# A change to a kernel

A Trainium2 kernel in raw Bass. Each change is traced through the code before it is run; then its result is given, and at the end why.

## The inputs

The reference program's inputs, by name, type and shape:

~~~text
x: float32 [64, 64, 128]
ctx_1024: float32 [64, 64, 128]
L0_xattn_Wq: float32 [64, 64]
L0_xattn_bq: float32 [64]
L0_xattn_Wk: float32 [64, 64]
L0_xattn_bk: float32 [64]
L0_xattn_Wv: float32 [64, 64]
L0_xattn_bv: float32 [64]
L0_xattn_Wo: float32 [64, 64]
L0_xattn_bo: float32 [64]
L0_ffn_Wq: float32 [128, 128]
L0_ffn_Wk: float32 [128, 128]
L0_ffn_Wv: float32 [128, 128]
L0_ffn_Wo: float32 [128, 128]
L0_ffn_Wff: float32 [128, 128]
L1_xattn_Wq: float32 [128, 128]
L1_xattn_bq: float32 [128]
L1_xattn_Wk: float32 [128, 128]
L1_xattn_bk: float32 [128]
L1_xattn_Wv: float32 [128, 128]
L1_xattn_bv: float32 [128]
L1_xattn_Wo: float32 [128, 128]
L1_xattn_bo: float32 [128]
L1_ffn_gate_w: float32 [8, 128]
L1_ffn_w1: float32 [8, 128, 352]
L1_ffn_w2: float32 [8, 352, 128]
L1_ffn_w3: float32 [8, 128, 352]
L2_xattn_Wq: float32 [128, 512]
L2_xattn_Wk: float32 [128, 512]
L2_xattn_Wv: float32 [128, 512]
L2_xattn_Wo: float32 [512, 128]
L2_xattn_bo: float32 [128]
L2_ffn_Wr: float32 [128, 8]
L2_ffn_br: float32 [8]
L2_ffn_W1: float32 [8, 128, 512]
L2_ffn_b1: float32 [8, 512]
L2_ffn_W2: float32 [8, 512, 128]
L2_ffn_b2: float32 [8, 128]
L3_xattn_Wq1: float32 [128, 128]
L3_xattn_Wk1: float32 [128, 128]
L3_xattn_Wv1: float32 [128, 128]
L3_xattn_Wq2: float32 [128, 128]
L3_xattn_Wk2: float32 [128, 128]
L3_xattn_Wv2: float32 [128, 128]
L3_xattn_fc1_w: float32 [128, 128]
L3_xattn_fc1_b: float32 [128]
L3_xattn_fc2_w: float32 [128, 128]
L3_xattn_fc2_b: float32 [128]
L3_xattn_ln1_g: float32 [128]
L3_xattn_ln1_b: float32 [128]
L3_xattn_ln2_g: float32 [128]
L3_xattn_ln2_b: float32 [128]
L3_xattn_ln3_g: float32 [128]
L3_xattn_ln3_b: float32 [128]
L3_ffn_W_r: float32 [128, 128]
L3_ffn_W_k: float32 [128, 128]
L3_ffn_W_v: float32 [128, 128]
L3_ffn_mu_r: float32 [128]
L3_ffn_mu_k: float32 [128]
~~~

## The kernel

This version passes the check below. Parts that the changes do not touch are left out, as marked.

~~~python
from contextlib import ExitStack
import numpy as np
import concourse.bass as bass
from concourse import mybir
F32 = mybir.dt.float32
BF16 = mybir.dt.bfloat16
U32 = mybir.dt.uint32
I32 = mybir.dt.int32
ALU = mybir.AluOpType
ACT = mybir.ActivationFunctionType
AX = mybir.AxisListType.X
P = 128
B, T, D = 64, 64, 128
NT = B // 2
NTOK = B * T
E = 8
# ... lines 17 to 19 left out
NEG = -1e30
CHUNK = 256
# ... lines 22 to 29 left out
def pipeline(eng, n, steps, straight=False, period=2):
# ... lines 31 to 35 left out
        for lag, fn in steps:
# ... lines 37 to 47 left out
def done(eng, sem, u, per=1):
    eng.wait_ge(sem, per * u + per)
def free(eng, sem, u, bufs=2, per=1):
    if isinstance(u, int) and u < bufs:
        return
    eng.wait_ge(sem, per * u + (per - per * bufs))
def landed(eng, sems, u, p):
    eng.wait_ge(sems[p], 8 * u + (16 - 8 * p))
def pack_layout():
    cols = {}
    at = 0
    for name, n in PACK:
        cols[name] = (at, n)
        at += n
    return cols, at
PACK = [
# ... lines 64 to 73 stand in the diff
    ("f2_wr", 8), ("f2_br", 8),
    ("a3_wq1", 128), ("a3_wk1", 128), ("a3_wv1", 128), ("a3_wq2", 128), ("a3_wk2", 128),
    ("a3_wv2", 128), ("a3_fc1", 128), ("a3_fc2", 128), ("a3_b1", 1), ("a3_b2", 128),
    ("a3_g1", 128), ("a3_c1", 128), ("a3_g2", 128), ("a3_c2", 128), ("a3_g3", 128), ("a3_c3", 128),
    ("f3_wr", 128), ("f3_wk", 128), ("f3_wv", 128), ("f3_mr", 1), ("f3_mk", 1),
]
COLS, PACKW = pack_layout()
# ... lines 81 to 83 left out
HEADS = 16
GH = 8
class Net:
    def __init__(self, nc, dram, W, X):
        self.nc, self.dram, self.W, self.X = nc, dram, W, X
        self.stale, self.current = [], []
    def w(self, name, lo=0, hi=None):
        at, n = COLS[name]
        return self.W[:, at + lo:at + (n if hi is None else hi)]
def opener(net, ctx, stage):
    nc = net.nc
    net.stale, net.current = net.current, []
    def sb(name, shape, dt=F32):
        return ctx.enter_context(nc.sbuf_tensor(f"{stage}_{name}", shape, dt))
    def ps(name, shape, dt=F32):
        return ctx.enter_context(nc.psum_tensor(f"{stage}_{name}", shape, dt))
    def sem(name):
        net.current.append(ctx.enter_context(nc.semaphore(f"{stage}_{name}")))
        return net.current[-1]
    return sb, ps, sem
def clear_stale(net, sp):
    for sem in net.stale:
        sp.sem_clear(sem)
class Bank:
    def __init__(self, n, uses):
        self.n, self.uses, self.order = n, uses, list(uses)
    def take(self, pe, name, u):
        at = self.order.index(name)
        lag = self.uses[name][0]
        before = [(m, u + lag - self.uses[m][0] - (k >= at)) for k, m in enumerate(self.order)]
        if isinstance(u, int):
            for m, v in before:
                v = min(v, self.n - 1)
                if v >= 0:
                    self.reader_done(pe, m, v)
        else:
            self.reader_done(pe, *before[at - 1])
    def reader_done(self, pe, m, u):
        _, sem, per, nth = self.uses[m]
        pe.wait_ge(sem, per * u + nth)
class LayerNorm:
    def __init__(self, net, sb, sem, xn, xn_used, ready=None):
# ... lines 126 to 130 left out
        self.half = sb("ln_half", [P, 2])
# ... lines 132 to 136 left out
        self.s_xn = sem("xn")
    def setup(self, pool):
        self.net.nc.gpsimd.memset(self.half[:, 0:1], -0.5).then_inc(self.s_half, 1)
        self.net.nc.gpsimd.memset(self.half[:, 1:2], LN_EPS).then_inc(self.s_half, 1)
        pool.wait_ge(self.s_half, 2)
    def vector_stats(self, dve, u, p):
        nc = self.net.nc
        if self.ready:
            done(dve, self.ready, u)
        free(dve, self.s_moments, u)
        if not isinstance(u, int):
            self.moments_waits(dve, u - 1)
        nc.vector.bn_stats(self.stats[:, p, :], self.net.X[:, u, :]).then_inc(self.s_stats, 1)
# ... lines 150 to 153 left out
    def vector_moments(self, dve, u, p):
        if isinstance(u, int):
            self.moments_waits(dve, u)
        self.net.nc.vector.bn_aggr(self.moments[:, p, :], self.stats[:, p, :]).then_inc(self.s_moments, 1)
    def pool_rstd(self, pool, u, p):
        nc = self.net.nc
        done(pool, self.s_moments, u)
        free(pool, self.s_xn, u)
        nc.gpsimd.tensor_tensor(self.rstd[:, p, 0:1], self.moments[:, p, 1:2], self.half[:, 1:2],
                                ALU.add).then_inc(self.s_vareps, 1)
        done(pool, self.s_vareps, u)
        nc.gpsimd.tensor_tensor(self.rstd[:, p, 1:2], self.rstd[:, p, 0:1], self.half[:, 0:1],
                                ALU.pow).then_inc(self.s_rstd, 1)
    def vector_apply(self, dve, u, p):
        done(dve, self.s_moments, u)
        done(dve, self.s_rstd, u)
        free(dve, self.xn_used, u)
        self.net.nc.vector.tensor_scalar(self.xn[:, p, :], self.net.X[:, u, :], self.moments[:, p, 0:1],
                                         self.rstd[:, p, 1:2], ALU.subtract, ALU.mult
                                         ).then_inc(self.s_xn, 1)
# ... lines 174 to 176 left out
        _, _, sem = opener(net, ctx, "load")
        s_first, s_zero = sem("weights"), sem("zero")
# ... lines 179 to 203 left out
def attention0_stage(net):
    nc, X, w = net.nc, net.X, net.w
    SCALE = 8 ** -0.5
    SG, HG, DEEP = 4, 4, 8
    with ExitStack() as ctx:
        sb, ps, sem = opener(net, ctx, "a0")
        xn = sb("xn", [P, 2, D])
        cK = sb("cK", [P, 2, D])
        cV = sb("cV", [P, 2, D])
# ... lines 213 to 219 left out
        mx = sb("mx", [P, 2, SG, HG])
# ... lines 221 to 225 left out
        identb = sb("identb", [P, P], BF16)
        rden = sb("rden", [P, D])
        zT = sb("zT", [P, 2, D])
        S = ps("S", [P, 2, 512])
# ... lines 230 to 232 left out
        pO = ps("pO", [P, 512])
        pY = ps("pY", [P, 512])
        pV, pM = pVM[:, 0:128], pVM[:, 256:320].bitcast(BF16)
        s_cK = [sem("cK_even"), sem("cK_odd")]
        s_cV = [sem("cV_even"), sem("cV_odd")]
        s_ones, s_qb, s_qb2, s_tb = sem("ones"), sem("qbias"), sem("qbias2"), sem("tables")
        s_wb, s_ob = sem("wo_bias"), sem("out_bias")
        s_proj, s_v, s_vs = sem("proj"), sem("v"), sem("v_out")
        s_cos, s_sin, s_rot, s_qk, s_msk = sem("cos"), sem("sin"), sem("rot"), sem("qk"), sem("masked")
        s_S, s_mx, s_split = sem("scores"), sem("max"), sem("split")
        s_mt, s_mts, s_ST, s_exp = sem("max_t"), sem("max_t_out"), sem("scores_t"), sem("exp")
        s_o, s_rd, s_zn, s_y, s_x = sem("o"), sem("rden"), sem("zn"), sem("y"), sem("x")
        ln = LayerNorm(net, sb, sem, xn, s_proj)
# ... lines 246 to 252 left out
            def load_for(tile, sems, reader):
                def fn(u, p):
                    free(sp, reader, u)
                    sp.dma_start(tile[:, p % 2, :], net.dram["ctx"][2 * u:2 * u + 2] if isinstance(u, int)
                                 else net.dram["ctx"][bass.ds(2 * u, 2)]).then_inc(sems[p % 2], 16)
                return fn
# ... lines 259 to 303 left out
            nc.vector.tensor_copy(identb[:, :], w("ident")).then_inc(s_tb, 1)
# ... lines 305 to 322 left out
                def fn(u, p):
                    dve.wait_ge(s_S, 2 * u + half + 1)
                    free(dve, s_split, u, per=5)
                    nc.vector.tensor_reduce(mx[:, p % 2, 2 * half:2 * half + 2],
                                            S[:, :, :].rearrange("p g (h k) -> p g h k", k=D), AX, ALU.max
                                            ).then_inc(s_mx, 1)
# ... lines 329 to 358 left out
            def exps(nth):
                def fn(u, p):
                    half = 1 - nth
                    act.wait_ge(s_ST, 2 * u + nth + 1)
                    free(act, s_o, u)
                    nc.scalar.activation(PT[:, p % 2, 2 * half:2 * half + 2].rearrange("p g h k -> p g (h k)"),
                                         ST[:, :, :], ACT.Exp, scale=SCALE).then_inc(s_exp, 1)
                return fn
# ... lines 367 to 453 left out
def key_attention0_stage(net):
    nc, X, w = net.nc, net.X, net.w
    SCALE = D ** -0.5
    SG, HG, RING, DEPTH = 4, 4, 8, 6
    with ExitStack() as ctx:
        sb, ps, sem = opener(net, ctx, "f0")
        xn = sb("xn", [P, 2, D])
        xT = sb("xT", [P, 2, P])
        qkv = sb("qkv", [P, RING, 3, P])
        spread = sb("spread", [P, 2, 2, HG, T])
        Pr = sb("Pr", [P, DEPTH, HEADS, T])
        mx = sb("mx", [P, 2, HEADS])
# ... lines 466 to 471 left out
        S = ps("S", [P, 2, 2, 512])
        pA = ps("pA", [P, 512])
        pZ = ps("pZ", [P, 2, 512])
        pY = ps("pY", [P, 512])
        s_zero = sem("zero")
        s_xt, s_xts, s_proj, s_qkv = sem("xt"), sem("xt_out"), sem("proj"), sem("qkv")
        s_spread = sem("spread")
        s_S, s_mx, s_sub, s_exp, s_sum = sem("scores"), sem("max"), sem("sub"), sem("exp"), sem("sum")
        s_rd, s_vs, s_z, s_zt, s_y = sem("rden"), sem("v_out"), sem("z"), sem("zt"), sem("y")
        s_sq, s_wz, s_wzs = sem("squares"), sem("wowff"), sem("wowff_out")
        ln = LayerNorm(net, sb, sem, xn, s_xt)
# ... lines 483 to 547 left out
            def exps(u, p):
                done(act, s_sub, u, per=2)
                nc.scalar.activation(Pr[:, u % DEPTH], Pr[:, u % DEPTH], ACT.Exp, scale=SCALE).then_inc(s_exp, 1)
# ... lines 551 to 563 left out
        def _(pe):
# ... lines 565 to 569 left out
                nc.tensor.transpose(pA[:, 384:512], xn[:, p, :], w("ident")).then_inc(s_xt, 1)
            def project(u, p):
# ... lines 572 to 577 left out
            def scores(half):
                def fn(u, p):
# ... lines 580 to 583 left out
                    for b in range(2):
                        for r in range(2):
                            at = 64 * r + 32 * half
                            rows = slice(at, at + 32)
# ... lines 588 to 593 left out
            def product_v(u, p):
                done(pe, s_vs, u)
                free(pe, s_zt, u, bufs=1)
                for j in range(HG):
                    for g in range(SG):
                        for b in range(2):
                            rows = slice(64 * b, 64 * b + 64)
                            i = nc.tensor.matmul(pZ[32 * g:32 * g + 32, b, 0:T], V[rows, p, g, 32 * j:32 * j + 32],
                                                 Pr[rows, u % DEPTH, HG * g + j, :], start=j == 0, stop=j == HG - 1)
                i.then_inc(s_z, 1)
            def output(u, p):
                done(pe, s_zt, u)
                free(pe, s_sq, u, bufs=1, per=2)
                nc.tensor.matmul(pY[:, 0:256], zT[:, p, :], wow[:, :], start=True, stop=True).then_inc(s_y, 1)
            pe.wait_ge(s_wzs, 2)
            pipeline(pe, NT, [(5, scores(0)), (3, project), (11, output), (5, scores(1)), (2, transpose_x), (9, product_v)],
                     straight=True)
def norm_gelu_stage(net):
    nc, X, Y = net.nc, net.X, net.Y
    PART = NT // 4
    with ExitStack() as ctx:
        sb, ps, sem = opener(net, ctx, "n0")
# ... lines 616 to 618 left out
        s_sq, s_ss, s_rt, s_v, s_m, s_g, s_x = [sem(n) for n in (
# ... lines 620 to 627 left out
        def _(pool):
            for k in range(4):
                pool.wait_ge(s_ss, k)
                nc.gpsimd.tensor_tensor(sq[:, :, :], part(Y, k), part(Y, k), ALU.mult).then_inc(s_sq, 1)
        @block.vector
        def _(dve):
# ... lines 634 to 638 left out
            nc.vector.tensor_scalar(root[:, 0], root[:, 0], L2_EPS, None, ALU.max).then_inc(s_v, 1)
            dve.wait_ge(s_v, 1)
            nc.vector.reciprocal(inv[:, 0], root[:, 0]).then_inc(s_v, 1)
            dve.wait_ge(s_v, 2)
            nc.vector.tensor_tensor(root[:, 1], root[:, 1], inv[:, 0], ALU.mult).then_inc(s_v, 1)
            dve.wait_ge(s_v, 3)
            nc.vector.tensor_scalar(root[:, 1], root[:, 1], L2_EPS, None, ALU.max).then_inc(s_v, 1)
            dve.wait_ge(s_v, 4)
            nc.vector.reciprocal(inv[:, 1], root[:, 1]).then_inc(s_v, 1)
            dve.wait_ge(s_v, 5)
            nc.vector.tensor_tensor(inv[:, 0], inv[:, 0], inv[:, 1], ALU.mult).then_inc(s_v, 1)
            dve.wait_ge(s_v, 6)
            for k in range(4):
                f = inv[:, 0, PART * k:PART * k + PART].unsqueeze(2).broadcast_to([P, PART, D])
                nc.vector.tensor_tensor(part(Y, k), part(Y, k), f, ALU.mult).then_inc(s_m, 1)
            for k in range(4):
                dve.wait_ge(s_g, k + 1)
                nc.vector.tensor_tensor(part(X, k), part(X, k), part(Y, k), ALU.add).then_inc(s_x, 1)
# ... lines 657 to 659 left out
            nc.scalar.activation(root[:, :, :], net.norms[:, :, :], ACT.Sqrt).then_inc(s_rt, 1)
            for k in range(4):
                act.wait_ge(s_m, k + 1)
                nc.scalar.activation(part(Y, k), part(Y, k), ACT.Gelu).then_inc(s_g, 1)
# ... lines 664 to 699 stand in the diff
        def _(sp):
            clear_stale(net, sp)
            def load_for(tile, sems, reader):
                def fn(u, p):
# ... lines 704 to 742 stand in the diff
                o = pO[:, 0:144].rearrange("p (h c) -> p h c", c=9)
                done(dve, s_o, u)
                nc.vector.reciprocal(rden[:, p], o[:, :, 8:9]).then_inc(s_rd, 1)
                done(dve, s_rd, u)
                free(dve, s_zt, u)
                nc.vector.tensor_tensor(zn[:, p, :].rearrange("p (h c) -> p h c", c=8), o[:, :, 0:8],
                                        rden[:, p].broadcast_to([P, HEADS, 8]), ALU.mult
# ... lines 750 to 786 stand in the diff
                for h in range(2):
                    r = slice(64 * h, 64 * h + 64)
                    i = nc.scalar.activation(
                        V[r, p, :, :, h, 0:8].rearrange("p b j c -> p (b j) c"),
                        pV[r, :].rearrange("p (n c) -> p n c", c=8), ACT.Copy)
                i.then_inc(s_vs, 1)
            def take_pt(g):
                def fn(u, p):
# ... lines 795 to 849 stand in the diff
                landed(pe, s_cV, u, p)
                turnsVZ.take(pe, "v", u)
                wv = w("a1_wv").rearrange("p (j h c) -> p h j c", h=2, c=8)
                for b in range(2):
                    for h in range(2):
                        i = nc.tensor.matmul(pV[64 * h:64 * h + 64, 64 * b:64 * b + 64],
                                             cV[:, p, 64 * b:64 * b + 64], wv[:, h],
                                             start=True, stop=True)
                i.then_inc(s_v, 1)
            def product_v(g):
                def fn(u, p):
                    pe.wait_ge(s_pts, 2 * u + g + 1)
# ... lines 862 to 870 stand in the diff
                    if g == 1:
                        i.then_inc(s_o, 1)
                return fn
            def transpose_z(u, p):
                done(pe, s_zn, u)
                turnsVZ.take(pe, "z", u)
# ... lines 877 to 888 stand in the diff
    with ExitStack() as ctx:
        sb, ps, sem = opener(net, ctx, "a2")
        xn = sb("xn", [P, 2, D])
        xT = sb("xT", [P, 2, P])
        cK = sb("cK", [P, 2, P])
        cV = sb("cV", [P, 2, P])
# ... lines 895 to 897 left out
        Pr = sb("Pr", [P, 2, 512])
        PT = sb("PT", [P, 2, 4, P])
        mx = sb("mx", [P, 2, 8])
# ... lines 901 to 903 left out
        S, pQ, pK, pV, pT, pZ = [ps(n, [P, 512]) for n in ("S", "pQ", "pK", "pV", "pT", "pZ")]
        pO = ps("pO", [P, 2, 512])
        s_ones, s_zero = sem("ones"), sem("zero")
        s_cK = [sem("cK_even"), sem("cK_odd")]
        s_cV = [sem("cV_even"), sem("cV_odd")]
        s_xt, s_xts, s_q, s_qs, s_k, s_ks = [sem(n) for n in ("xt", "xt_out", "q", "q_out", "k", "k_out")]
        s_v, s_vs, s_S, s_mx, s_sub, s_exp = [sem(n) for n in ("v", "v_out", "scores", "max", "sub", "exp")]
        s_pt, s_pts, s_o, s_rd, s_zn = [sem(n) for n in ("pt", "pt_out", "o", "rden", "zn")]
        s_zt, s_zts, s_y, s_add, s_x = [sem(n) for n in ("zt", "zt_out", "y", "bias_added", "x")]
        combine = Combine(net, net.routing, sem)
        ln = LayerNorm(net, sb, sem, xn, s_xt, combine.s_x)
        block = ctx.enter_context(nc.Block())
        @block.sync
        def _(sp):
            clear_stale(net, sp)
            def load_for(tile, sems, reader):
                def fn(u, p):
                    free(sp, reader, u)
                    sp.dma_start(tile[:, p, :], net.dram["ctxT"][u]).then_inc(sems[p], 16)
                return fn
            pipeline(sp, NT, [(1, load_for(cK, s_cK, s_k)), (3, load_for(cV, s_cV, s_v))])
        @block.gpsimd
        def _(pool):
            ln.setup(pool)
            nc.gpsimd.memset(k[:, :, :, :, :], 0.0).then_inc(s_zero, 1)
            nc.gpsimd.memset(V[:, :, :, :, :, :], 0.0).then_inc(s_ones, 1)
            for h in range(2):
                pool.wait_ge(s_ones, h + 1)
                nc.gpsimd.memset(V[64 * h:64 * h + 64, :, :, :, h, 64:65], 1.0).then_inc(s_ones, 1)
            pool.wait_ge(s_ones, 3)
# ... lines 934 to 937 left out
        def _(dve):
            dve.wait_ge(s_zero, 1)
# ... lines 940 to 946 left out
            def softmax(u, p):
                Sh = S[:, :].rearrange("p (h k) -> p h k", k=T)
                done(dve, s_S, u)
                nc.vector.tensor_reduce(mx[:, p, :], Sh, AX, ALU.max).then_inc(s_mx, 1)
                done(dve, s_mx, u)
                free(dve, s_pt, u)
                nc.vector.tensor_tensor(Pr[:, p, :].rearrange("p (h k) -> p h k", k=T), Sh,
                                        mx[:, p, :].unsqueeze(2).broadcast_to([P, 8, T]),
                                        ALU.subtract).then_inc(s_sub, 1)
            def normalise(u, p):
# ... lines 957 to 964 left out
            def residual(u, p):
# ... lines 966 to 974 left out
        def _(act):
            act.wait_ge(s_ones, 3)
            def take_xt(u, p):
# ... lines 978 to 980 left out
            def take_q(u, p):
                done(act, s_q, u)
                free(act, s_S, u)
                nc.scalar.activation(q[:, p].rearrange("p j t -> p (j t)"), pQ[:, :], ACT.Copy
                                     ).then_inc(s_qs, 1)
            def take_v(u, p):
# ... lines 987 to 993 left out
            def exps(u, p):
                done(act, s_sub, u)
                nc.scalar.activation(Pr[:, p, :], Pr[:, p, :], ACT.Exp, scale=SCALE).then_inc(s_exp, 1)
            def take_pt(u, p):
                done(act, s_pt, u)
                free(act, s_o, u)
                nc.scalar.activation(PT[:, p].rearrange("p j t -> p (j t)"), pT[:, :], ACT.Copy
                                     ).then_inc(s_pts, 1)
# ... lines 1002 to 1015 left out
                nc.tensor.transpose(pQ[:, 0:128], xn[:, p, :], w("ident")).then_inc(s_xt, 1)
# ... lines 1017 to 1039 left out
            def scores(u, p):
                done(pe, s_qs, u)
                done(pe, s_ks, u)
                free(pe, s_sub, u, bufs=1)
                for b in range(2):
                    r = slice(64 * b, 64 * b + 64)
                    for j in range(4):
                        i = nc.tensor.matmul(S[r, P * j:P * j + P], q[:, p, j, r], k[:, p, j, :, r],
                                             start=True, stop=True)
                i.then_inc(s_S, 1)
            def transpose_p(u, p):
                done(pe, s_exp, u)
                free(pe, s_pts, u, bufs=1)
                for j in range(4):
                    i = nc.tensor.transpose(pT[:, P * j:P * j + P], Pr[:, p, P * j:P * j + P], w("ident"))
                i.then_inc(s_pt, 1)
# ... lines 1056 to 1070 left out
                    i = nc.tensor.transpose(pZ[:, P * j:P * j + P], zn[:, p, P * j:P * j + P], w("ident"))
# ... lines 1072 to 1085 left out
    def __init__(self, net, sb, sem, name, used=None):
# ... lines 1087 to 1090 left out
        self.half = sb(name + "_half", [P, 2])
# ... lines 1092 to 1110 left out
    def pool_rstd(self, pool, u, p):
        nc = self.net.nc
        done(pool, self.s_moments, u)
        nc.gpsimd.tensor_tensor(self.rstd[:, p, :, 0:1], self.moments[:, p, :, 1:2],
                                self.half[:, 1:2].unsqueeze(1).broadcast_to([P, 2, 1]), ALU.add
                                ).then_inc(self.s_vareps, 1)
        done(pool, self.s_vareps, u)
        nc.gpsimd.tensor_tensor(self.rstd[:, p, :, 1:2], self.rstd[:, p, :, 0:1],
                                self.half[:, 0:1].unsqueeze(1).broadcast_to([P, 2, 1]), ALU.pow
                                ).then_inc(self.s_rstd, 1)
    def vector_apply(self, dve, u, p, src, dsts):
        done(dve, self.s_moments, u)
        done(dve, self.s_rstd, u)
        if self.used is not None:
            free(dve, self.used, u)
        for t in range(2):
            for dst in dsts(t):
                i = self.net.nc.vector.tensor_scalar(dst, src(t), self.moments[:, p, t, 0:1],
                                                     self.rstd[:, p, t, 1:2], ALU.subtract, ALU.mult)
        i.then_inc(self.s_out, 1)
# ... lines 1131 to 1140 left out
    nc, X, Y, R, w = net.nc, net.X, net.Y, net.R, net.w
    SCALE = 8 ** -0.5
    i2 = "2" if cross else "1"
    with ExitStack() as ctx:
        sb, ps, sem = opener(net, ctx, "c3" if cross else "s3")
        xs = sb("xs", [P, 2, 2, D])
        xT = sb("xT", [P, 2, 2 * P])
# ... lines 1148 to 1154 left out
        mx = sb("mx", [P, 2, 2])
        Pr = sb("Pr", [P, 2, 2, P])
# ... lines 1157 to 1159 left out
        pX, pQ, pV, pS = [ps(n, [P, 512]) for n in ("pX", "pQ", "pV", "pS")]
        pL, pT, pO = [ps(n, [P, 512]) for n in ("pL", "pT", "pO")]
        s_zero, s_ones = sem("zero"), sem("ones")
        s_xs, s_xt, s_xts, s_qk, s_qks, s_v, s_vs = [sem(n) for n in (
            "xs", "xt", "xt_out", "qk", "qk_out", "v", "v_out")]
        s_S, s_Se, s_nz, s_L, s_len, s_pad, s_e1, s_e2, s_mx, s_sub, s_exp = [sem(n) for n in (
            "scores", "scores_out", "nonzero", "first_row", "lengths", "pad", "masked", "masked2",
            "max", "sub", "exp")]
        s_pt, s_pts, s_o, s_rd, s_y, s_g, s_b = [sem(n) for n in (
            "pt", "pt_out", "o", "rden", "y", "gain", "bias")]
# ... lines 1170 to 1240 left out
                nc.vector.tensor_tensor(pad[:, p], w("iota64").unsqueeze(1).broadcast_to([P, 2, T]),
                                        ln_[:, p].unsqueeze(2).broadcast_to([P, 2, T]), ALU.is_ge
                                        ).then_inc(s_pad, 1)
# ... lines 1244 to 1292 left out
            def exps(u, p):
                done(act, s_sub, u)
                free(act, s_pt, u)
                for b in range(2):
                    r = slice(64 * b, 64 * b + 64)
                    i = nc.scalar.activation(Pr[r, p, :, r], pad[r, p], ACT.Exp, scale=SCALE)
                i.then_inc(s_exp, 1)
            def take_pt(u, p):
                done(act, s_pt, u)
                free(act, s_o, u)
                nc.scalar.activation(PT[:, p].rearrange("p a t -> p (a t)"), pT[:, 0:2 * P], ACT.Copy
                                     ).then_inc(s_pts, 1)
# ... lines 1305 to 1312 left out
                    i = nc.tensor.transpose(pX[:, P * t:P * t + P], xs[:, p, t], w("ident"))
# ... lines 1314 to 1330 left out
            def scores(u, p):
                done(pe, s_qks, u)
                free(pe, s_Se, u, bufs=1)
                for t in range(2):
                    for b in range(2):
                        c = slice(P * t + T * b, P * t + T * b + T)
                        i = nc.tensor.matmul(pS[T * b:T * b + T, T * t:T * t + T], qk[:, p, 0, c],
                                             qk[:, p, 1, c], start=True, stop=True)
                i.then_inc(s_S, 1)
# ... lines 1340 to 1342 left out
                nc.tensor.matmul(pL[:, 0:2 * T], w("sel0"), nz[:, p].rearrange("p a k -> p (a k)"),
                                 start=True, stop=True).then_inc(s_L, 1)
            def transpose_p(u, p):
                done(pe, s_exp, u)
                free(pe, s_pts, u, bufs=1)
                for t in range(2):
                    i = nc.tensor.transpose(pT[:, P * t:P * t + P], Pr[:, p, t], w("ident"))
                i.then_inc(s_pt, 1)
            def product_v(u, p):
                done(pe, s_pts, u)
                done(pe, s_vs, u)
                free(pe, s_y, u, bufs=1)
                for t in range(2):
                    i = nc.tensor.matmul(pO[:, (D + 1) * t:(D + 1) * (t + 1)], PT[:, p, t], tile_of(V, u, t),
                                         start=True, stop=True)
                i.then_inc(s_o, 1)
# ... lines 1359 to 1361 left out
    nc, X, Y, w = net.nc, net.X, net.Y, net.w
    xs, xT, h, y = sb("xs", [P, 2, 2, D]), sb("xT", [P, 2, 2 * P]), sb("h", [P, 2, 2 * P]), sb("y", [P, 2, 2, D])
    pX, pH, pO = ps("pX", [P, 512]), ps("pH", [P, 512]), ps("pO", [P, 512])
    s_xs, s_xt, s_xts, s_h, s_hs, s_o, s_y1, s_y, s_g, s_b, s_x = [sem(n) for n in (
        "xs", "xt", "xt_out", "h", "h_out", "o", "y1", "y", "gain", "bias", "x")]
# ... lines 1367 to 1408 left out
                i = nc.tensor.transpose(pX[:, P * t:P * t + P], xs[:, p, t], w("ident"))
# ... lines 1410 to 1425 left out
    nc, X, w = net.nc, net.X, net.w
    xs = sb("xs", [P, 2, 2, D])
    xT = sb("xT", [P, 2, 4, T + 1])
# ... lines 1429 to 1432 left out
    pX, pR, pK, pW = [ps(n, [P, 512]) for n in ("pX", "pR", "pK", "pW")]
    s_mu, s_zero, s_xt, s_xts, s_part, s_mix, s_r, s_rs, s_k, s_k1, s_k2, s_w, s_o, s_x = [
        sem(n) for n in ("mu", "zero", "xt", "xt_out", "part", "mix", "r", "r_out", "k", "k1", "k2",
                         "w", "o", "x")]
# ... lines 1437 to 1545 left out
class Routing:
    def __init__(self, net, first):
        nc, ctx = net.nc, net.ctx
        name = "r1" if first else "r2"
        def sb(n, shape, dt=F32):
            return ctx.enter_context(nc.sbuf_tensor(f"{name}_{n}", shape, dt))
# ... lines 1552 to 1618 left out
def route_stage(net, rt):
# ... lines 1620 to 1623 left out
    with ExitStack() as ctx:
        sb, ps, sem = opener(net, ctx, "t1" if first else "t2")
        L = rt.logits
# ... lines 1627 to 1769 left out
def experts_stage(net, rt):
# ... lines 1771 to 1779 left out
    NSL = CHUNK // P
# ... lines 1781 to 1909 left out
class Combine:
# ... lines 1911 to 1927 left out
    def add_weighted(self, dve, u):
        net, v = self.net, self.net.nc.vector
        rows = (pair(net.Y, u), pair(net.R, u))
# ... lines 1931 to 1940 left out
    def add(self, pool, u):
        net = self.net
        self.arrive(pool, u)
        x, rows = net.X[:, u, :], (net.Y[:, u, :], net.R[:, u, :])
# ... lines 1945 to 1977 left out
def build(nc, dram):
    with ExitStack() as ctx:
        W = ctx.enter_context(nc.sbuf_tensor("W", [P, PACKW], F32))
        X = ctx.enter_context(nc.sbuf_tensor("X", [P, NT, D], F32))
# ... lines 1982 to 1985 left out
        net.Y = ctx.enter_context(nc.sbuf_tensor("Y", [P, NT, D], F32))
        net.R = ctx.enter_context(nc.sbuf_tensor("R", [P, NT, D], F32))
# ... lines 1988 to 1995 left out
def constants():
    p = np.arange(P)
    one = np.float32
# ... lines 1999 to 2007 left out
    ang = np.arange(D, dtype=one)[None, :] * theta[d % 2][:, None]
    rotates = (d < 4)[:, None]
    c["cos"] = np.where(rotates, np.cos(ang), 1).astype(one)
    c["sin"] = np.where(rotates, np.where((d < 2)[:, None], -np.sin(ang), np.sin(ang)), 0).astype(one)
    c["tri"] = (p[:, None] < p[None, :]).astype(one)
    c["sel0"] = (p[:, None] == 64 * (p[None, :] // 64)).astype(one)
    k = np.arange(64)
# ... lines 2015 to 2021 stand in the diff
    n = np.arange(TOPK * NT)
    c["spare"] = (NTOK * TOPK + P * n[None, :] + p[:, None]).astype(one)
    return c
def lay_out(inp):
    c = constants()
    def bd(w):
        z = np.zeros((P, P), np.float32)
# ... lines 2029 to 2031 left out
    def rows(v):
        return np.broadcast_to(v[None, :], (P, v.size))
    def col(v):
        return v.reshape(-1, 1)
# ... lines 2036 to 2043 left out
    c["a0_bias"] = np.stack([np.concatenate([v, v]) for v in b], 1)
    c["f0_wq"], c["f0_wk"], c["f0_wv"] = g["L0_ffn_Wq"], g["L0_ffn_Wk"], g["L0_ffn_Wv"]
    c["f0_wo"], c["f0_woT"] = g["L0_ffn_Wo"], g["L0_ffn_Wo"].T
    c["f0_wff"] = g["L0_ffn_Wff"]
# ... lines 2048 to 2055 stand in the diff
    c["a2_wo"] = g["L2_xattn_Wo"].reshape(4, P, D).transpose(1, 0, 2).reshape(P, 512)
    c["a2_bo"] = rows(g["L2_xattn_bo"])
    c["f2_wr"], c["f2_br"] = g["L2_ffn_Wr"], rows(g["L2_ffn_br"])
    for m in ("Wq1", "Wk1", "Wv1", "Wq2", "Wk2", "Wv2"):
        c["a3_" + m.lower()] = g["L3_xattn_" + m]
    c["a3_fc1"], c["a3_fc2"] = g["L3_xattn_fc1_w"], g["L3_xattn_fc2_w"]
    c["a3_b1"], c["a3_b2"] = col(g["L3_xattn_fc1_b"]), rows(g["L3_xattn_fc2_b"])
# ... lines 2063 to 2084 left out
def kernel(**inputs):
# ... lines 2086 to 2089 left out
    dram = {n[3:-5]: nc.dram_tensor(n, a.shape, mybir.dt.from_np(a.dtype), kind="ExternalInput").ap()
            for n, a in arrays.items()}
    dram["out"] = nc.dram_tensor("out_0_dram", (B, T, D), F32, kind="ExternalOutput").ap()
    dram["slots_in"] = nc.dram_tensor("slots_in", (2 * NTOK * TOPK, D), F32).ap()
    dram["slots_out"] = nc.dram_tensor("slots_out", (NCH1 * CHUNK, D), F32).ap()
# ... lines 2095 to 2097 left out
~~~

## The check

Each version is built for the chip and then run in the instruction-level simulator with its race detector on. The run must end, and the outputs must be finite and agree with the reference within bounds. A version can fail by a data race, a semaphore race, a deadlock, NaN or inf, wrong values, a read of memory that it has not written, or a refusal by the build. The simulator fills memory that was never written with NaN and refuses most reads of bytes that still belong to an earlier tile.

## Change 1, to the kernel above

~~~diff
--- before.py
+++ after.py
@@ -64,10 +64,10 @@
     ("ident", 128), ("mask4", 4), ("minus12", 4), ("ones4", 128), ("maskB", 8), ("cos", 128), ("sin", 128),
     ("a0_wq", 128), ("a0_wqr", 128), ("a0_wk", 128), ("a0_wkr", 128), ("a0_wv", 128), ("a0_wo", 128),
     ("a0_bias", 6),
-    ("ones", 128), ("tri", 128), ("sel0", 128), ("iota64", 64), ("causal", 64), ("allow1", 64),
+    ("ones", 128), ("tri", 128), ("sel0", 128), ("iota64", 64), ("causal", 64), ("hide1", 64), ("rows1", 64),
     ("rank8", 8), ("iota8", 8), ("chunk0", NCH1), ("spare", TOPK * NT),
     ("f0_wq", 128), ("f0_wk", 128), ("f0_wv", 128), ("f0_woT", 128), ("f0_wo", 128), ("f0_wff", 128),
-    ("a1_wq", 128), ("a1_wk", 128), ("a1_wv", 128), ("a1_wo", 128), ("a1_bq", 2), ("a1_bk", 2),
+    ("a1_wq", 128), ("a1_wk", 128), ("a1_wv", 128), ("a1_wo", 128), ("a1_bq", 1), ("a1_bk", 1),
     ("a1_bv", 1), ("a1_bo", 128),
     ("f1_gate", 8),
     ("a2_wq", 512), ("a2_wk", 512), ("a2_wv", 512), ("a2_wo", 512), ("a2_bo", 128),
@@ -664,36 +664,37 @@
 def attention1_stage(net):
     nc, X, w = net.nc, net.X, net.w
     SCALE = 8 ** -0.5
+    HG = 4
     with ExitStack() as ctx:
         sb, ps, sem = opener(net, ctx, "a1")
         xn = sb("xn", [P, 2, D])
         xT = sb("xT", [P, 2, P])
         cK = sb("cK", [P, 2, P])
         cV = sb("cV", [P, 2, P])
-        blk = sb("blk", [P, 2, 2, P])
-        spread = sb("spread", [P, 2, 2, GH, T])
-        Pr = sb("Pr", [P, 2, 2, GH * T])
-        mx = sb("mx", [P, 2, 2, GH])
+        qT = sb("q", [P, 2, P])
+        spread = sb("spread", [P, 2, 2, HG, T])
+        Pr = sb("Pr", [P, 2, HEADS * T])
+        mx = sb("mx", [P, 2, HEADS])
         V = sb("V", [P, 2, 2, 8, 2, 9])
         PT = sb("PT", [P, 2, 8, P])
         zn = sb("zn", [P, 2, D])
         zT = sb("zT", [P, 2, P])
         rden = sb("rden", [P, 2, HEADS, 1])
-        allow = sb("allow", [P, T], BF16)
-        identb = sb("identb", [P, P], BF16)
-        S = ps("S", [P, 2, 512])
-        PTp = ps("PTp", [P, 2, 512])
-        pXY, pA, pVZ, pO = [ps(n, [P, 512]) for n in ("pXY", "pA", "pVZ", "pO")]
-        pX, pY, pV, pZ = pXY[:, 0:128], pXY[:, 128:256], pVZ[:, 0:128], pVZ[:, 128:256]
-        s_ones, s_zero, s_tb = sem("ones"), sem("zero"), sem("tables")
+        hide = sb("hide", [P, HG, T], BF16)
+        rows = sb("rows", [P, T], BF16)
+        S = ps("S", [P, 2, 2, 512])
+        PTp = ps("PTp", [P, 512])
+        pA, pVZ, pO = [ps(n, [P, 512]) for n in ("pA", "pVZ", "pO")]
+        pX, pY, pV, pZ = pA[:, 384:512], pVZ[:, 256:384], pVZ[:, 0:128], pVZ[:, 128:256]
+        s_ones, s_tb, s_bo = sem("ones"), sem("tables"), sem("bias_added")
         s_cK = [sem("cK_even"), sem("cK_odd")]
         s_cV = [sem("cV_even"), sem("cV_odd")]
         s_xt, s_xts, s_proj = sem("xt"), sem("xt_out"), sem("proj")
-        s_blk, s_spread = sem("blk"), sem("spread")
+        s_q, s_spread = sem("q"), sem("spread")
         s_S, s_mx, s_sub, s_exp = sem("scores"), sem("max"), sem("sub"), sem("exp")
         s_pt, s_pts, s_v, s_vs = sem("pt"), sem("pt_out"), sem("v"), sem("v_out")
         s_o, s_rd, s_zn, s_zt, s_zts = sem("o"), sem("rden"), sem("zn"), sem("zt"), sem("zt_out")
-        s_y, s_add, s_x = sem("y"), sem("added"), sem("x")
+        s_y, s_x = sem("y"), sem("x")
         ln = LayerNorm(net, sb, sem, xn, s_xt)
         block = ctx.enter_context(nc.Block())
         @block.sync
@@ -704,39 +705,42 @@
                     free(sp, reader, u)
                     sp.dma_start(tile[:, p, :], net.dram["ctxT"][u]).then_inc(sems[p], 16)
                 return fn
-            pipeline(sp, NT, [(2, load_for(cK, s_cK, s_proj)), (4, load_for(cV, s_cV, s_v))])
+            pipeline(sp, NT, [(2, load_for(cK, s_cK, s_proj)), (4, load_for(cV, s_cV, s_v))], straight=True)
         @block.gpsimd
         def _(pool):
             ln.setup(pool)
-            nc.gpsimd.memset(blk[:, :, :, :], 0.0).then_inc(s_zero, 1)
             nc.gpsimd.memset(V[:, :, :, :, :, :], 0.0).then_inc(s_ones, 1)
             for h in range(2):
                 pool.wait_ge(s_ones, h + 1)
                 nc.gpsimd.memset(V[64 * h:64 * h + 64, :, :, :, h, 8:9], 1.0).then_inc(s_ones, 1)
             pool.wait_ge(s_ones, 3)
-            pipeline(pool, NT, [(1, lambda u, p: ln.pool_rstd(pool, u, p))])
+            def add_bias(u, p):
+                done(pool, ln.s_xn, u)
+                nc.gpsimd.tensor_tensor(X[:, u, :], X[:, u, :], w("a1_bo"), ALU.add).then_inc(s_bo, 1)
+            pipeline(pool, NT, [(1, lambda u, p: ln.pool_rstd(pool, u, p)), (3, add_bias)], straight=True)
         @block.vector
         def _(dve):
-            mask = w("maskB").unsqueeze(2).broadcast_to([P, GH, T])
-            nc.vector.tensor_copy(allow[:, :], w("allow1")).then_inc(s_tb, 1)
-            nc.vector.tensor_copy(identb[:, :], w("ident")).then_inc(s_tb, 1)
+            mask = w("mask4").unsqueeze(2).broadcast_to([P, HG, T])
+            nc.vector.tensor_copy(hide[:, :, :], w("hide1").unsqueeze(1).broadcast_to([P, HG, T])
+                                  ).then_inc(s_tb, 1)
+            nc.vector.tensor_copy(rows[:, :], w("rows1")).then_inc(s_tb, 1)
             def take_spread(u, p):
-                done(dve, s_blk, u)
+                done(dve, s_proj, u)
                 free(dve, s_S, u, per=2)
-                for g in range(2):
-                    src = pA[:, 384 + T * g:384 + T * g + T].unsqueeze(1).broadcast_to([P, GH, T])
-                    i = nc.vector.scalar_tensor_tensor(spread[:, p, g], src, w("a1_bk")[:, g:g + 1],
-                                                       mask, ALU.add, ALU.mult)
+                for b in range(2):
+                    src = pA[:, 128 + T * b:128 + T * b + T].unsqueeze(1).broadcast_to([P, HG, T])
+                    i = nc.vector.scalar_tensor_tensor(spread[:, p, b], src, w("a1_bk"), mask, ALU.add, ALU.mult)
                 i.then_inc(s_spread, 1)
-            def softmax(g):
+            def softmax(half):
                 def fn(u, p):
-                    Sg = S[:, g, :].rearrange("p (h k) -> p h k", k=T)
-                    dve.wait_ge(s_S, 2 * u + g + 1)
-                    nc.vector.tensor_reduce(mx[:, p, g, :], Sg, AX, ALU.max).then_inc(s_mx, 1)
-                    dve.wait_ge(s_mx, 2 * u + g + 1)
+                    Sg = S[:, half, :, 0:256].rearrange("p r (h k) -> p r h k", k=T)
+                    top = mx[:, p].rearrange("p (r u h) -> p r u h", r=2, u=2)[:, :, half]
+                    out = Pr[:, p].rearrange("p (r u h k) -> p r u h k", r=2, u=2, k=T)[:, :, half]
+                    dve.wait_ge(s_S, 2 * u + half + 1)
+                    nc.vector.tensor_reduce(top, Sg, AX, ALU.max).then_inc(s_mx, 1)
+                    dve.wait_ge(s_mx, 2 * u + half + 1)
                     free(dve, s_pt, u, per=2)
-                    nc.vector.tensor_tensor(Pr[:, p, g, :].rearrange("p (h k) -> p h k", k=T), Sg,
-                                            mx[:, p, g, :].unsqueeze(2).broadcast_to([P, GH, T]),
+                    nc.vector.tensor_tensor(out, Sg, top.unsqueeze(3).broadcast_to([P, 2, HG, T]),
                                             ALU.subtract).then_inc(s_sub, 1)
                 return fn
             def normalise(u, p):
@@ -750,37 +754,25 @@
                                         ).then_inc(s_zn, 1)
             def residual(u, p):
                 done(dve, s_y, u)
-                nc.vector.tensor_tensor(X[:, u, :], pY, X[:, u, :], ALU.add).then_inc(s_add, 1)
-                done(dve, s_add, u)
-                nc.vector.tensor_tensor(X[:, u, :], X[:, u, :], w("a1_bo"), ALU.add).then_inc(s_x, 1)
-            pipeline(dve, NT, [(0, lambda u, p: ln.vector_stats(dve, u, p)),
-                               (1, lambda u, p: ln.vector_moments(dve, u, p)), (10, normalise),
-                               (2, lambda u, p: ln.vector_apply(dve, u, p)), (7, softmax(0)),
-                               (11, residual), (7, softmax(1)), (5, take_spread)])
+                done(dve, s_bo, u)
+                nc.vector.tensor_tensor(X[:, u, :], pY, X[:, u, :], ALU.add).then_inc(s_x, 1)
+            pipeline(dve, NT, [(10, normalise), (2, lambda u, p: ln.vector_apply(dve, u, p)), (7, softmax(0)),
+                               (4, take_spread), (1, lambda u, p: ln.vector_moments(dve, u, p)),
+                               (0, lambda u, p: ln.vector_stats(dve, u, p)), (7, softmax(1)), (11, residual)], straight=True)
         @block.scalar
         def _(act):
-            act.wait_ge(s_zero, 1)
             act.wait_ge(s_ones, 3)
             def take_xt(u, p):
                 done(act, s_xt, u)
                 free(act, s_proj, u)
                 nc.scalar.activation(xT[:, p, :], pX, ACT.Copy).then_inc(s_xts, 1)
-            def take_blk(u, p):
+            def take_q(u, p):
                 done(act, s_proj, u)
                 free(act, s_S, u, per=2)
-                for b in range(2):
-                    r = slice(64 * b, 64 * b + 64)
-                    for g in range(2):
-                        i = nc.scalar.activation(blk[r, p, g, 64 * b:64 * b + 64],
-                                                 pA[r, 256 + T * g:256 + T * g + T], ACT.Identity,
-                                                 bias=w("a1_bq")[r, g:g + 1])
-                i.then_inc(s_blk, 1)
-            def exps(g):
-                def fn(u, p):
-                    act.wait_ge(s_sub, 2 * u + g + 1)
-                    nc.scalar.activation(Pr[:, p, g, :], Pr[:, p, g, :], ACT.Exp, scale=SCALE
-                                         ).then_inc(s_exp, 1)
-                return fn
+                nc.scalar.activation(qT[:, p, :], pA[:, 0:128], ACT.Identity, bias=w("a1_bq")).then_inc(s_q, 1)
+            def exps(u, p):
+                done(act, s_sub, u, per=2)
+                nc.scalar.activation(Pr[:, p, :], Pr[:, p, :], ACT.Exp, scale=SCALE).then_inc(s_exp, 1)
             def take_v(u, p):
                 done(act, s_v, u)
                 free(act, s_o, u)
@@ -795,55 +787,61 @@
                     free(act, s_o, u)
                     act.wait_ge(s_pt, 2 * u + g + 1)
                     nc.scalar.activation(PT[:, p, 4 * g:4 * g + 4].rearrange("p j q -> p (j q)"),
-                                         PTp[:, g, :], ACT.Copy).then_inc(s_pts, 1)
+                                         PTp[:, :], ACT.Copy).then_inc(s_pts, 1)
                 return fn
             def take_zt(u, p):
                 done(act, s_zt, u)
                 free(act, s_y, u)
                 nc.scalar.activation(zT[:, p, :], pZ, ACT.Identity, bias=w("a1_bv")).then_inc(s_zts, 1)
-            pipeline(act, NT, [(10, take_zt), (8, take_v), (3, take_xt), (8, take_pt(0)),
-                               (8, take_pt(1)), (7, exps(0)), (7, exps(1)), (4, take_blk)])
-        turnsXY = Bank(NT, {"y": (11, s_x, 1, 1), "xt": (3, s_xts, 1, 1)})
-        turnsVZ = Bank(NT, {"z": (10, s_zts, 1, 1), "v": (8, s_vs, 1, 1)})
+            pipeline(act, NT, [(8, take_pt(0)), (4, take_q), (7, exps), (8, take_pt(1)), (10, take_zt),
+                               (8, take_v), (3, take_xt)], straight=True)
+        turnsVZ = Bank(NT, {"z": (10, s_zts, 1, 1), "v": (8, s_vs, 1, 1), "y": (11, s_x, 1, 1)})
         @block.tensor
         def _(pe):
             def transpose_x(u, p):
                 done(pe, ln.s_xn, u)
-                turnsXY.take(pe, "xt", u)
+                free(pe, s_xts, u, bufs=1)
+                free(pe, s_q, u, bufs=1)
+                free(pe, s_spread, u, bufs=1)
                 nc.tensor.transpose(pX, xn[:, p, :], w("ident")).then_inc(s_xt, 1)
             def project(u, p):
                 done(pe, s_xts, u)
                 landed(pe, s_cK, u, p)
+                free(pe, s_q, u, bufs=1)
                 free(pe, s_spread, u, bufs=1)
-                for b in range(2):
-                    r = slice(64 * b, 64 * b + 64)
-                    for g in range(2):
-                        c = slice(64 * g, 64 * g + 64)
-                        nc.tensor.matmul(pA[r, 256 + T * g:256 + T * g + T], w("a1_wq")[:, c],
-                                         xT[:, p, r], start=True, stop=True)
-                        i = nc.tensor.matmul(pA[r, 384 + T * g:384 + T * g + T], w("a1_wk")[:, c],
-                                             cK[:, p, r], start=True, stop=True)
-                i.then_inc(s_proj, 1)
-            def scores(g):
+                nc.tensor.matmul(pA[:, 0:128], w("a1_wq"), xT[:, p, :], start=True, stop=True)
+                nc.tensor.matmul(pA[:, 128:256], w("a1_wk"), cK[:, p, :], start=True, stop=True
+                                 ).then_inc(s_proj, 1)
+            def scores(half):
                 def fn(u, p):
-                    done(pe, s_spread, u)
+                    if half == 0:
+                        done(pe, s_spread, u)
+                        done(pe, s_q, u)
                     if not (isinstance(u, int) and u == 0):
-                        pe.wait_ge(s_sub, 2 * u + (g - 1))
-                    nc.tensor.matmul(S[:, g, :], identb[:, :],
-                                     allow[:, :].unsqueeze(1).broadcast_to([P, GH, T]),
-                                     start=True, stop=False)
-                    nc.tensor.matmul(S[:, g, :], blk[:, p, g, :],
-                                     spread[:, p, g].rearrange("p h t -> p (h t)"),
-                                     start=False, stop=True).then_inc(s_S, 1)
+                        pe.wait_ge(s_sub, 2 * u + (half - 1))
+                    for b in range(2):
+                        for r in range(2):
+                            at = 64 * r + 32 * half
+                            nc.tensor.matmul(S[64 * b:64 * b + 64, half, r, 0:256], rows[at:at + 32, :],
+                                             hide[at:at + 32].rearrange("p h k -> p (h k)"),
+                                             start=True, stop=False)
+                    for b in range(2):
+                        for r in range(2):
+                            at = 64 * r + 32 * half
+                            i = nc.tensor.matmul(S[64 * b:64 * b + 64, half, r, 0:256],
+                                                 qT[at:at + 32, p, T * b:T * b + T],
+                                                 spread[at:at + 32, p, b].rearrange("p h t -> p (h t)"),
+                                                 start=False, stop=True)
+                    i.then_inc(s_S, 1)
                 return fn
             def transpose_p(g):
                 def fn(u, p):
-                    pe.wait_ge(s_exp, 2 * u + g + 1)
-                    if not (isinstance(u, int) and u == 0):
-                        pe.wait_ge(s_pts, 2 * u + (g - 1))
+                    done(pe, s_exp, u)
+                    if not (isinstance(u, int) and 2 * u + g == 0):
+                        pe.wait_ge(s_pts, 2 * u + g)
                     for j in range(4):
-                        i = nc.tensor.transpose(PTp[:, g, P * j:P * j + P],
-                                                Pr[:, p, g, P * j:P * j + P], w("ident"))
+                        at = 512 * g + P * j
+                        i = nc.tensor.transpose(PTp[:, P * j:P * j + P], Pr[:, p, at:at + P], w("ident"))
                     i.then_inc(s_pt, 1)
                 return fn
             def values(u, p):
@@ -862,9 +860,9 @@
                     if g == 0:
                         done(pe, s_vs, u)
                         free(pe, s_zn, u, bufs=1)
-                    for b in range(2):
-                        r = slice(64 * b, 64 * b + 64)
-                        for j in range(4 * g, 4 * g + 4):
+                    for j in range(4 * g, 4 * g + 4):
+                        for b in range(2):
+                            r = slice(64 * b, 64 * b + 64)
                             i = nc.tensor.matmul(pO[r, 18 * j:18 * j + 18], PT[:, p, j, r],
                                                  V[:, p, b, j].rearrange("p h c -> p (h c)"),
                                                  start=True, stop=True)
@@ -877,12 +875,12 @@
                 nc.tensor.transpose(pZ, zn[:, p, :], w("ident")).then_inc(s_zt, 1)
             def output(u, p):
                 done(pe, s_zts, u)
-                turnsXY.take(pe, "y", u)
+                turnsVZ.take(pe, "y", u)
                 nc.tensor.matmul(pY, zT[:, p, :], w("a1_wo"), start=True, stop=True).then_inc(s_y, 1)
             pe.wait_ge(s_tb, 2)
-            pipeline(pe, NT, [(10, transpose_z), (11, output), (9, product_v(0)), (9, product_v(1)),
-                              (8, values), (8, transpose_p(0)), (8, transpose_p(1)), (3, transpose_x),
-                              (6, scores(0)), (6, scores(1)), (4, project)])
+            pipeline(pe, NT, [(10, transpose_z), (8, transpose_p(0)), (6, scores(0)), (4, project),
+                              (8, transpose_p(1)), (8, values), (6, scores(1)), (11, output),
+                              (9, product_v(0)), (9, product_v(1)), (3, transpose_x)], straight=True)
 def attention2_stage(net):
     nc, X, w = net.nc, net.X, net.w
     SCALE = 64 ** -0.5
@@ -2015,7 +2013,9 @@
     c["iota64"] = np.broadcast_to(k, (P, 64)).astype(one)
     q = (p % 64)[:, None]
     c["causal"] = np.where(k[None, :] > q, one(NEG), one(0)).astype(one)
-    c["allow1"] = np.where(k[None, :] // 4 <= q, one(0), one(NEG)).astype(one)
+    r = (p % 32)[:, None]
+    c["hide1"] = np.where((k[None, :] // 4 > r) & (r < 16), one(NEG), one(0)).astype(one)
+    c["rows1"] = ((k[None, :] == r) & (r < 16)).astype(one)
     c["rank8"] = np.broadcast_to(8 - np.arange(8), (P, 8)).astype(one)
     c["iota8"] = np.broadcast_to(np.arange(8), (P, 8)).astype(one)
     c["chunk0"] = np.broadcast_to(np.arange(NCH1) * CHUNK, (P, NCH1)).astype(one)
@@ -2048,8 +2048,7 @@
     for n, m in (("a1_wq", "Wq"), ("a1_wk", "Wk"), ("a1_wv", "Wv"), ("a1_wo", "Wo")):
         c[n] = g["L1_xattn_" + m].T
     for n, m in (("a1_bq", "bq"), ("a1_bk", "bk")):
-        v = g["L1_xattn_" + m].reshape(2, 64).T
-        c[n] = np.concatenate([v, v], 0)
+        c[n] = col(g["L1_xattn_" + m])
     c["a1_bv"], c["a1_bo"] = col(g["L1_xattn_bv"]), rows(g["L1_xattn_bo"])
     c["f1_gate"] = g["L1_ffn_gate_w"].T
     c["a2_wq"], c["a2_wk"], c["a2_wv"] = g["L2_xattn_Wq"], g["L2_xattn_Wk"], g["L2_xattn_Wv"]
~~~

### Trace

1. Hunks in order.
   - PACK: `allow1` becomes `hide1` and `rows1`; `a1_bq` and `a1_bk` shrink to 1 column.
   - Buffers: `blk` goes, `qT` comes, `spread` becomes 4 heads wide, and `Pr` and `mx` are flattened. S takes 4 banks, PTp 1, and pX moves into pA. pY moves into pVZ. `s_q` and `s_bo` are new; `s_blk`, `s_zero` and `s_add` go.
   - SP and Pool: straight pipelines, with `add_bias` on Pool.
   - DVE: `take_spread` waits on `s_proj`, softmax works by half, `residual` is one add, and the order is new.
   - ACT: `take_q`, one `exps` per pair, one PTp bank, new order.
   - PE: `turnsVZ` has z, v, y; `scores` uses 32-row slices; new order.
   - Constants: `hide1`, `rows1` and the bias columns.

2. Do the PSUM tensors fit? S [P,2,2,512] fp32 has 4 banks; PTp, pA, pVZ and pO have one each. The sum is 8, which is the count per partition.

3. Does the new mask equal the old one? With r = p % 32, `rows1[p,k]` is 1 only for k == r and r < 16. The product over 32 rows gives query q < 16 the row `hide1[q]`, NEG where k//4 > q. For q ≥ 16 it gives 0, and k//4 is at most 15, so the old mask also allowed everything. The product 0 × NEG is finite. The values agree.

4. Are the score groups safe? For fixed `half` and `r`, bank (half, r) receives only row tile at = 64r + 32·half. The two b outputs lie on partitions 0-63 and 64-127. The four `start=True` matmuls touch four bank and quadrant areas, and each is followed by its own `start=False`. No group clears another. The head index r·8 + half·4 + h matches rows 64r + 32·half of qT with 8 channels per head, provided that `mask4` selects 8-row groups within 32; the shape and the other stage's constant are consistent with that.

5. Are `tables` and `ones` covered? DVE increments `s_tb` twice and PE waits for 2. The V memsets keep `act.wait_ge(s_ones, 3)`. All of qT, spread and Pr is written before the reads: q through `s_q`, spread through `s_spread`, Pr through two `s_sub` increments per pair.

6. Does `add_bias` race on X? It waits on `ln.s_xn`, so the DVE apply has read X[:, u], and stats were earlier. `residual` waits on `s_bo` and `s_y`. The accesses to X[:, u] are ordered.

7. Is pA ordered between engines? `transpose_x` and `project` wait for both `s_q` and `s_spread` of u−1, so PE writes follow those reads. The two readers are different. ACT `take_q` has `done(act, s_proj, u)` and reads `pA[:, 0:128]`. DVE `take_spread` has `done(dve, s_proj, u)` and reads `pA[:, 128:256]`. The former `done(dve, s_blk, u)` had put the DVE read after the ACT reads. Now nothing orders the two reads of one bank. The Trainium skill's PSUM page says that any two different engines on one bank and quadrant collide, reads against reads included. This is an open hazard; whether the detector counts two reads is not shown.

8. Which trip order do the engines follow? The printed lines show `for lag, fn in steps`; the body is left out. `Bank.take` computes `u + lag - self.uses[m][0] - (k >= at)`, which treats trip t as running each step for t − lag in list order. That reading is used below.

9. What does PE wait for in `values`? Bank order is z, v, y, so at = 1 and lag = 8. For z the term is u + 8 − 10 − 0 = u − 2. At trip 10, `values(2)` waits for z 0, that is s_zts ≥ 1. For v it is u−1 = 1, and for y it is u−4, skipped. PE trip 10 is: transpose_z(0), transpose_p0(2), scores0(4), project(6), transpose_p1(2), values(2), scores1(4), and later steps. Thus scores1(4) cannot issue until take_zt(0) completes.

10. Where is take_zt(0) on ACT? ACT trip 10 is: take_pt0(2), take_q(6), exps(3), take_pt1(2), take_zt(0). `take_q(6)` has `free(act, s_S, u, per=2)`: the wait is 2·6 + (2 − 4) = 10. Scores increment `s_S` once per half, so 10 arrives only with scores1(4).

11. Does another path supply the value? Before PE trip 10, scores 0 to 3 gave 8 increments. scores0(4) gives 9. The tenth is scores1(4), behind values(2). The chain is take_q(6) → scores1(4) → values(2) → take_zt(0) → behind take_q(6) in ACT's stream. Each link is a printed wait or program order. Lookahead over LDWEIGHTS does not help, because the skill's TensorE page keeps matmuls in program order.

12. Do earlier trips get through? At trip 8, take_q(4) waits for s_S ≥ 6, from scores1(2). Before it stand transpose_p1(0), which needs s_pts ≥ 1 from take_pt0(0), first on ACT, and values(0), whose Bank terms are negative. Trip 9 likewise has values(1) with z −1, skipped. The stop is at trip 10. The old ACT order had `take_zt` first and `take_blk` last, so that cycle did not exist.

13. Does DVE add anything? At trip 10 `take_spread(6)` also waits for s_S ≥ 10 and would hang with them. `normalise(0)` is first in its list, so z 0 itself can be produced; the block is only at take_zt.

14. Weighing. The wait cycle of steps 9 to 11 holds on every schedule and involves no timing. The pA read pair of step 7 opens at trip 4, but its detection as a conflict between two reads is less certain. The forecast is a deadlock in the a1 stage at trip 10, with the pA bank conflict as the alternative first report.

Verdict before the run: it deadlocks (chance of passing: 4 in 100).

### Result

The version failed with a data race.

~~~text
PsumBankConflict: PSUM bank conflict (core 0): DVE READ(a1_pA) and the earlier Activation READ(a1_pA) both use PSUM bank 5, partitions 0-31, and nothing orders them: the earlier instruction is Activation instruction #583 and engine DVE is only synchronized with Activation instructions through #582.
Prior Instruction I-10304 : ACT Activation wait:S[a1_proj]>=1 out=[dt.float32@a1_q_set:[[256, 128], [1, 128]]] in=[dt.float32@a1_pA_set:[[512, 128], [1, 128]], dt.float32@W_set+3342:[[7980, 128], [1, 1]], 1, 0] func=ActivationFunctionType.Identity  update:S[a1_q]++1
Current Instruction I-9315 : DVE TensorScalarPtr wait:S[a1_proj]>=1 out=[dt.float32@a1_spread_set:[[1024, 128], [1, 256]]] in=[dt.float32@a1_pA_set+128:[[512, 128], [0, 4], [1, 64]], dt.float32@W_set+3343:[[7980, 128], [1, 1]], dt.float32@W_set+128:[[7980, 128], [1, 4], [0, 64]]] op0=AluOpType.add reverse0=False op1=AluOpType.mult reverse1=False apply_transpose=False is_tensor_scalar_addr=False is_scalar_tensor_tensor=True is_tensor_tensor_scan=False negate_second_output=False 
~~~

## Trying a fix

Step 7 found the reported fault: DVE `take_spread(0)` and Activation `take_q(0)`, instruction #583, both wait only for `a1_proj>=1` and read `a1_pA`, bank 5. Steps 9 to 11 found the ACT wait cycle; a DVE one at trip 7 precedes it: `take_spread(3)` needs `scores(1)` of pair 1, which needs the later `softmax(1)` of pair 0.

~~~diff
--- before.py
+++ after.py
@@ -726,5 +726,5 @@
             nc.vector.tensor_copy(rows[:, :], w("rows1")).then_inc(s_tb, 1)
             def take_spread(u, p):
-                done(dve, s_proj, u)
+                done(dve, s_q, u)
                 free(dve, s_S, u, per=2)
                 for b in range(2):
@@ -758,6 +758,7 @@
                 nc.vector.tensor_tensor(X[:, u, :], pY, X[:, u, :], ALU.add).then_inc(s_x, 1)
             pipeline(dve, NT, [(10, normalise), (2, lambda u, p: ln.vector_apply(dve, u, p)), (7, softmax(0)),
-                               (4, take_spread), (1, lambda u, p: ln.vector_moments(dve, u, p)),
-                               (0, lambda u, p: ln.vector_stats(dve, u, p)), (7, softmax(1)), (11, residual)], straight=True)
+                               (1, lambda u, p: ln.vector_moments(dve, u, p)),
+                               (0, lambda u, p: ln.vector_stats(dve, u, p)), (7, softmax(1)), (4, take_spread),
+                               (11, residual)], straight=True)
         @block.scalar
         def _(act):
@@ -794,5 +795,5 @@
                 free(act, s_y, u)
                 nc.scalar.activation(zT[:, p, :], pZ, ACT.Identity, bias=w("a1_bv")).then_inc(s_zts, 1)
-            pipeline(act, NT, [(8, take_pt(0)), (4, take_q), (7, exps), (8, take_pt(1)), (10, take_zt),
+            pipeline(act, NT, [(8, take_pt(0)), (7, exps), (8, take_pt(1)), (10, take_zt), (4, take_q),
                                (8, take_v), (3, take_xt)], straight=True)
         turnsVZ = Bank(NT, {"z": (10, s_zts, 1, 1), "v": (8, s_vs, 1, 1), "y": (11, s_x, 1, 1)})
~~~

`s_q` puts each DVE read of `pA` after the ACT read and, through it, after `project`. With `take_q` behind `take_zt` and `take_spread` behind `softmax(1)`, `scores(1)` waits on nothing behind its own dependants, and `transpose_x` still comes after both. One trip then orders without a cycle, and no buffer grows. The remaining risk is that this order assumes trip t runs each step for t minus its lag; the `pipeline` body and `moments_waits` are left out. Chance of passing: 85 in 100.

The patched version passed the check.

The run confirms that the patched version ends with right values and no reported conflict; it was not run on a chip. Waiting on `s_q` cures the `pA` fault and gives up the overlap of the two reads; `take_q` waiting on `s_spread`, with the lists ordered to suit, would be another place. The cause states both cycles flatly, though they rest on the left-out `pipeline` body. No run tested the two reordering hunks alone.

## Why change 1 failed

Two different engines may not access one PSUM bank and quadrant at once. Disjoint columns do not help, and reads against reads are included. The rule comes from the Trainium skill's PSUM page. Before the change `done(dve, s_blk, u)` put the DVE read of `pA` after the ACT reads.

The second fault, a wait cycle on DVE from trip 7 and another on ACT at trip 10, is likely and not shown, since the body of `pipeline` is left out and the race stopped the failing run first. The rule is that a step must not wait, through another engine, for a step that its own engine issues later. The old lists kept it: DVE had `(7, softmax(1)), (5, take_spread)`, and ACT had `take_zt` first and `take_blk` last.

A chip would be harmed where the reads overlap, which is likely since one semaphore releases both: that page measured ScalarE-read with VectorE-read as `PSUM_COLLISION`, mostly with wrong data. This kernel was not run on a chip.

The trace in hindsight. Step 7 found the fault, then hedged with "whether the detector counts two reads is not shown". Step 14 ranked it below a hang at trip 10 while placing it at trip 4. The result shows that the detector counts two reads.

Steps 12 and 13 are false in part under step 8's trip reading: step 12 where it puts the stop at trip 10, and step 13 where it has the block only at `take_zt`. At trip 7 `take_spread(3)` waits for `s_S` >= 2·3 + (2 − 4) = 4, and the fourth increment comes from `scores(1)` of pair 1. That step waits for `s_sub` >= 2, given by `softmax(1)` of pair 0, listed after `take_spread` in the same trip. So earlier trips do not get through, and DVE does add a cycle.

Under the same reading the patched version has neither. `softmax(1)` now precedes `take_spread`, and `take_zt` precedes `take_q`, with the two buffers of `qT` and `spread` kept.

To carry over. When a change replaces a wait on another reader's semaphore with a wait on the common producer, check whether two engines now read one PSUM bank and quadrant unordered, even at disjoint columns. Rank two faults by the first pair or trip at which each is met.
